# A change to a kernel

A Trainium2 kernel in raw Bass. Each change is traced through the code before it is run; then its result is given, and at the end why.

## The inputs

The reference program's inputs, by name, type and shape:

~~~text
L0_attn_hidden_states: float32 [2, 1024, 512]
L0_attn_Wq: float32 [384, 512]
L0_attn_Wk: float32 [384, 512]
L0_attn_Wv: float32 [384, 512]
L0_attn_Wo: float32 [512, 384]
L0_attn_Wb: float32 [6, 512]
L0_attn_Wa: float32 [6, 512]
L0_attn_Wg: float32 [384, 512]
L0_attn_conv_q: float32 [384, 4]
L0_attn_conv_k: float32 [384, 4]
L0_attn_conv_v: float32 [384, 4]
L0_attn_o_norm_w: float32 [64]
L0_attn_A_log: float32 [6]
L0_attn_dt_bias: float32 [6]
L0_ffn_gate_W_packed: int32 [4096, 256]
L0_ffn_gate_scales: float32 [4096, 16]
L0_ffn_up_W_packed: int32 [4096, 256]
L0_ffn_up_scales: float32 [4096, 16]
L0_ffn_down_W_packed: int32 [512, 2048]
L0_ffn_down_scales: float32 [512, 128]
L1_attn_wq_d: float32 [512, 64]
L1_attn_wkv_d: float32 [512, 64]
L1_attn_wq_u: float32 [64, 256]
L1_attn_wk_u: float32 [64, 256]
L1_attn_wv_u: float32 [64, 512]
L1_attn_wo: float32 [512, 512]
L1_ffn_w_gate: float32 [512, 2048]
L1_ffn_w_up: float32 [512, 2048]
L1_ffn_w_down: float32 [2048, 512]
~~~

## The kernel

This version passes the check below. Parts that the changes do not touch are left out, as marked.

~~~python
from contextlib import ExitStack
import numpy as np
import concourse.bass as bass
from concourse import mybir
F32 = mybir.dt.float32
F32R = mybir.dt.float32r
F16 = mybir.dt.float16
BF16 = mybir.dt.bfloat16
I32 = mybir.dt.int32
ALU = mybir.AluOpType
ACT = mybir.ActivationFunctionType
AX = mybir.AxisListType
P = 128
BATCH, SEQ, DIM = 2, 1024, 512
TOKENS = BATCH * SEQ
TILES = TOKENS // P
KT = DIM // P
TB = 512
# ... lines 19 to 21 left out
class Scope:
    def __init__(self, nc, prefix):
        self.nc, self.prefix, self.stack, self.sems = nc, prefix, ExitStack(), []
# ... lines 25 to 32 left out
    def sb(self, name, shape, dt=F32):
        return self.stack.enter_context(self.nc.sbuf_tensor(f"{self.prefix}_{name}", shape, dt))
    def ps(self, name, shape, dt=F32):
        return self.stack.enter_context(self.nc.psum_tensor(f"{self.prefix}_{name}", shape, dt))
    def sem(self, name):
        self.sems.append(self.nc.alloc_semaphore(name=f"{self.prefix}_{name}"))
        return self.sems[-1]
    def block(self):
        return self.stack.enter_context(self.nc.Block())
def matmul3(pe, out, w_hi, w_lo, x_hi, x_lo, start, stop):
    pe.matmul(out, w_hi, x_hi, start=start, stop=False)
    pe.matmul(out, w_hi, x_lo, start=False, stop=False)
    return pe.matmul(out, w_lo, x_hi, start=False, stop=stop)
# ... lines 46 to 55 left out
        normed = s.sb("normed", [P, 2, DIM])
        turned = [s.ps(f"turned{b}", [P, KT, P]) for b in range(2)]
        stats_done, moments, rstd_done = s.sem("stats_done"), s.sem("moments"), s.sem("rstd_done")
        const_ready = s.sem("const_ready")
        normed_done, turned_done = s.sem("normed_done"), s.sem("turned_done")
        hi_done, lo_done = s.sem("hi_done"), s.sem("lo_done")
        block = s.block()
        @block.gpsimd
        def _(pool):
            pool.memset(power[:], -0.5).then_inc(const_ready, 1)
            pool.wait_ge(const_ready, 1)
            pool.wait_ge(moments, 7)
            pool.tensor_tensor(rstd[:], var[:], power[:], ALU.pow).then_inc(rstd_done, 1)
# ... lines 69 to 90 left out
            def low(i, b):
                dve.wait_ge(hi_done, i + 1)
                cols = bass.ts(i, P)
                dve.tensor_tensor(feat_lo[:, :, cols], turned[b][:], feat_hi[:, :, cols].bitcast(F32),
                                  ALU.subtract).then_inc(lo_done, 1)
# ... lines 96 to 101 left out
        def _(pe):
            pe.sem_inc(turned_done, 2)
            with pe.Fori(0, TILES // 2) as i:
                for b in range(2):
                    pe.wait_ge(normed_done, 2 * i + b + 1)
                    pe.wait_ge(lo_done, 2 * i + b + 1)
                    for kt in range(KT):
                        last = pe.transpose(turned[b][:, kt, :], normed[:, b, feature_tiles(kt)], ident[:])
                    last.then_inc(turned_done, 1)
        @block.scalar
        def _(act):
            with act.Fori(0, TILES // 2) as i:
                for b in range(2):
                    act.wait_ge(turned_done, 2 * i + b + 3)
                    act.copy(feat_hi[:, :, bass.ts(2 * i + b, P)], turned[b][:]).then_inc(hi_done, 1)
# ... lines 117 to 124 left out
        scale = s.sb("scale", [P, FP4_COLS])
# ... lines 126 to 136 left out
        loaded = s.sem("loaded")
# ... lines 138 to 143 left out
        block = s.block()
# ... lines 145 to 286 left out
            def body(it, last):
                for t in range(STEPS):
                    n = STEPS * it + t
                    if not (last and t == STEPS - 1):
                        nxt = t + 1
                        gate_up(n + 1, 2 * it + nxt // BLOCKS, (nxt // BLOCKS) % 2, nxt % BLOCKS)
                    down(n, t // BLOCKS, t)
# ... lines 294 to 298 left out
KEY = HEADS0 * HEAD_DIM0
CT = KEY // P
CHUNK = P
CHUNKS = SEQ // CHUNK
BH = BATCH * HEADS0
# ... lines 304 to 310 left out
    return np.ascontiguousarray(np.stack([np.asarray(m, np.float32) for m in out], 1))
# ... lines 312 to 322 left out
        arrived = s.sem("arrived")
# ... lines 324 to 327 left out
        block = s.block()
        @block.sync
        def _(sp):
            sp.dma_start(taps[:], conv_w.rearrange("p i t -> p (i t)")).then_inc(arrived, 16)
            for tile in range(CT):
                for q in range(3):
                    if tile:
                        sp.wait_ge(w_lo_done, 3 * (tile - 1) + q + 1)
                    sp.dma_start(w32[q][:], w_qkv[tile, q]).then_inc(arrived_w[q], 16)
        @block.gpsimd
        def _(pool):
            pool.memset(padded[:, :, 0:CONV - 1], 0.0).then_inc(zeroed, 1)
# ... lines 340 to 414 left out
        rows = s.sb("rows", [P, KEY + 2 * HEADS0])
# ... lines 416 to 420 left out
        arrived = s.sem("arrived")
# ... lines 422 to 425 left out
        block = s.block()
        @block.sync
        def _(sp):
            sp.dma_start(w32[:], w_gate.rearrange("k p n -> p k n")).then_inc(arrived, 16)
            sp.dma_start(rows[:], head_rows.partition_broadcast(P)).then_inc(arrived, 16)
        @block.gpsimd
        def _(pool):
            with pool.Fori(0, TILES // 2) as i:
                for b in range(2):
                    pool.wait_ge(product_done, 2 * i + b + 1)
                    cols = bass.ts(2 * i + b, P)
                    pool.tensor_copy(tile_hi[:, b], feat_hi[:, :, cols]).then_inc(tiled, 1)
                    pool.tensor_copy(tile_lo[:, b], feat_lo[:, :, cols]).then_inc(tiled, 1)
# ... lines 439 to 499 left out
def delta_rule(nc, stream, ident, mask, hidden, qkv, beta, decay, w_out):
    with Scope(nc, "dr") as s:
# ... lines 502 to 519 left out
        att = s.sb("att", [P, BH, P])
# ... lines 521 to 528 left out
        arrived, residual_in = s.sem("arrived"), s.sem("residual_in")
# ... lines 530 to 532 left out
        turned, sums_done, dlog_done, fm_turned, kk_done, qk_done, t0_turned = (
            s.sem(x) for x in ("turned", "sums_done", "dlog_done", "fm_turned", "kk_done", "qk_done", "t0_turned"))
        y_ps, z_ps, w_ps, u_ps, o_ps, state_ps, o_turned, out_ps = (
            s.sem(x) for x in ("y_ps", "z_ps", "w_ps", "u_ps", "o_ps", "state_ps", "o_turned", "out_ps"))
# ... lines 537 to 539 left out
        summed, normed, scaled, small, a_done, att_done, tt_done, y_done, t_done = (
            s.sem(x) for x in ("summed", "normed", "scaled", "small", "a_done", "att_done", "tt_done", "y_done", "t_done"))
# ... lines 542 to 544 left out
        block = s.block()
# ... lines 546 to 566 left out
        def _(sp):
            sp.dma_start(w32, w_out.rearrange("(k p) n -> p k n", p=P)).then_inc(arrived, 16)
            with sp.Fori(0, CHUNKS) as c:
                for b in range(BATCH):
                    sp.wait_ge(gated, 2 * c + b + 1)
                    rows = hidden[bass.ds((b * CHUNKS + c) * P, P), :]
                    sp.dma_start(stream[:, tile_of(b, c), :], rows).then_inc(residual_in, 16)
# ... lines 574 to 639 left out
        def _(dve):
# ... lines 641 to 644 left out
            with dve.Fori(0, CHUNKS) as c:
# ... lines 646 to 724 left out
                for b in range(BATCH):
                    dve.wait_ge(out_ps, 2 * c + b + 1)
                    row = stream[:, tile_of(b, c), :]
                    bank = banks[(7, 0)[b]][:].rearrange("p (o n) -> p o n", o=1)
                    dve.tensor_tensor(row, row, bank, ALU.add).then_inc(written, 1)
        @block.tensor
        def _(pe):
            pe.wait_ge(w_lo_done, 1)
            pe.wait_ge(const_done, 2)
            with pe.Fori(0, CHUNKS) as c:
# ... lines 735 to 761 left out
                for kind, done in ((0, kk_done), (1, qk_done)):
                    pe.wait_ge(fm_done, 6 * c + 6)
                    for i in (0, 1, 2, 3, 4, 5, 6, 7, 8, 10, 9, 11):
                        b, h = divmod(i, HEADS0)
                        bank, col = (i % 2, i // 2) if i < 8 else (2, i - 8)
# ... lines 767 to 780 left out
                for level in range(LEVELS):
# ... lines 782 to 793 left out
                    for f in range(FOURS):
                        pe.wait_ge(y_done, FOURS * (LEVELS * c + level) + f + 1)
                        for j in range(4):
                            i = 4 * f + j
                            cols = slice(j * P, (j + 1) * P)
# ... lines 799 to 839 left out
                for b in range(BATCH):
# ... lines 841 to 844 left out
                    last.then_inc(out_ps, 1)
# ... lines 846 to 855 left out
HEADS1, HALF, HEAD_DIM1, LATENT = 16, 16, 32, 64
QUAD = 4
QUADS = HEADS1 // QUAD
QTILES = SEQ // P
STACK = 4 * HALF
def latents(nc, feat_hi, feat_lo, w_down, w_value, lat_hi, lat_lo, values):
    with Scope(nc, "lat") as s:
        wd32 = s.sb("wd32", [P, KT, P])
        wv32 = s.sb("wv32", [P, DIM])
        wd_hi, wd_lo = s.sb("wd_hi", [P, KT, P], F32R), s.sb("wd_lo", [P, KT, P], F32R)
        wv_hi, wv_lo = s.sb("wv_hi", [P, DIM], F32R), s.sb("wv_lo", [P, DIM], F32R)
        lat_ps = [s.ps(f"lat{b}", [P, TB]) for b in range(2)]
        val_ps = [s.ps(f"val{b}", [P, DIM]) for b in range(2)]
        arrived = s.sem("arrived")
        w_hi_done, w_lo_done = s.sem("w_hi_done"), s.sem("w_lo_done")
        lat_done, val_done = s.sem("lat_done"), s.sem("val_done")
        hi_done, lo_done = s.sem("hi_done"), s.sem("lo_done")
# ... lines 873 to 878 stand in the diff
            sp.dma_start(wv32[KV, :], w_value).then_inc(arrived, 16)
        @block.scalar
        def _(act):
            act.wait_ge(arrived, 32)
            act.copy(wd_hi[:], wd32[:]).then_inc(w_hi_done, 1)
            act.copy(wv_hi[KV, :], wv32[KV, :]).then_inc(w_hi_done, 1)
            for b in range(BLOCKS):
                act.wait_ge(lat_done, b + 1)
# ... lines 887 to 893 stand in the diff
            dve.wait_ge(w_hi_done, 2)
            dve.tensor_tensor(wd_lo[:], wd32[:], wd_hi[:].bitcast(F32), ALU.subtract).then_inc(w_lo_done, 1)
            dve.tensor_tensor(wv_lo[KV, :], wv32[KV, :], wv_hi[KV, :].bitcast(F32),
                              ALU.subtract).then_inc(w_lo_done, 1)
            for b in range(BLOCKS):
                dve.wait_ge(hi_done, b + 1)
                cols = slice(b * TB, (b + 1) * TB)
                dve.tensor_tensor(lat_lo[:, cols], lat_ps[b % 2][:], lat_hi[:, cols].bitcast(F32),
# ... lines 902 to 909 stand in the diff
            pe.wait_ge(w_lo_done, 2)
            for b in range(BLOCKS):
                if b >= 2:
                    pe.wait_ge(lo_done, b - 1)
                cols = slice(b * TB, (b + 1) * TB)
                for kt in range(KT):
                    last = matmul3(pe, lat_ps[b % 2][:], wd_hi[:, kt, :], wd_lo[:, kt, :],
                                   feat_hi[:, kt, cols], feat_lo[:, kt, cols], kt == 0, kt == KT - 1)
                last.then_inc(lat_done, 1)
            for i in range(TILES):
                if i % SUB == 0:
                    pe.wait_ge(lo_done, i // SUB + 1)
                if i >= 2:
                    pe.wait_ge(val_lo_done, i - 1)
# ... lines 924 to 1143 stand in the diff
        w32 = s.sb("w32", [P, kts, DIM])
        w_hi, w_lo = s.sb("w_hi", [P, kts, DIM], F32R), s.sb("w_lo", [P, kts, DIM], F32R)
        source = s.sb("source", [P, 2, width])
        x_hi, x_lo = s.sb("x_hi", [P, 2, kts, P], F32R), s.sb("x_lo", [P, 2, kts, P], F32R)
        turned = [s.ps(f"turned{b}", [P, kts, P]) for b in range(2)]
        out_ps = [s.ps(f"out{b}", [P, DIM]) for b in range(2)]
        arrived, w_hi_done, w_lo_done = s.sem("arrived"), s.sem("w_hi_done"), s.sem("w_lo_done")
        source_done, turned_done = s.sem("source_done"), s.sem("turned_done")
        hi_done, lo_done, out_done, added = (s.sem(x) for x in ("hi_done", "lo_done", "out_done", "added"))
        block = s.block()
        @block.sync
        def _(sp):
# ... lines 1156 to 1165 stand in the diff
            act.copy(w_hi[:], w32[:]).then_inc(w_hi_done, 1)
            with act.Fori(0, TILES // 2) as i:
                for b in range(2):
                    act.wait_ge(turned_done, 2 * i + b + 3)
                    act.wait_ge(out_done, 2 * i + b + 1)
                    act.copy(x_hi[:, b], turned[b][:]).then_inc(hi_done, 1)
        @block.vector
        def _(dve):
            dve.wait_ge(w_hi_done, 1)
            dve.tensor_tensor(w_lo[:], w32[:], w_hi[:].bitcast(F32), ALU.subtract).then_inc(w_lo_done, 1)
            dve.sem_inc(lo_done, 2)
            dve.sem_inc(added, 2)
            with dve.Fori(0, TILES // 2) as i:
                for b in range(2):
                    dve.wait_ge(hi_done, 2 * i + b + 1)
                    dve.tensor_tensor(x_lo[:, b], turned[b][:], x_hi[:, b].bitcast(F32),
                                      ALU.subtract).then_inc(lo_done, 1)
                for b in range(2):
                    dve.wait_ge(out_done, 2 * i + b + 3)
                    tile = stream[:, bass.ds(2 * i + b, 1), :]
                    dve.tensor_tensor(tile, tile, out_ps[b][:], ALU.add).then_inc(added, 1)
        @block.tensor
        def _(pe):
            pe.sem_inc(turned_done, 2)
            pe.sem_inc(out_done, 2)
            pe.wait_ge(w_lo_done, 1)
            with pe.Fori(0, TILES // 2) as i:
                for b in range(2):
                    pe.wait_ge(source_done, 2 * i + b + 1)
                    pe.wait_ge(lo_done, 2 * i + b + 1)
                    for k in range(kts):
                        last = pe.transpose(turned[b][:, k, :], source[:, b, k * P:(k + 1) * P], ident[:])
                    last.then_inc(turned_done, 1)
                for b in range(2):
                    pe.wait_ge(lo_done, 2 * i + b + 3)
                    pe.wait_ge(added, 2 * i + b + 1)
                    for k in range(kts):
                        last = matmul3(pe, out_ps[b][:], x_hi[:, b, k, :], x_lo[:, b, k, :],
# ... lines 1204 to 1220 stand in the diff
def sparse_feed_forward(nc, stream, feat_hi, feat_lo, weights):
    with Scope(nc, "sp") as s:
        WIDE = 4 * DIM
        staged = [s.sb(f"staged{b}", [P, WIDE]) for b in range(2)]
        w_hi = [s.sb(f"w_hi{q}", [P, WIDE], F32R) for q in range(3)]
        w_lo = [s.sb(f"w_lo{q}", [P, WIDE], F32R) for q in range(3)]
        silu = s.sb("silu", [P, 2, TB])
        hidden = s.sb("hidden", [P, 4, TB])
        size = s.sb("size", [P, 4, TB])
        beats = s.sb("beats", [P, 6, TB], BF16)
        wins = s.sb("wins", [P, 4, TB], BF16)
        h_hi = s.sb("h_hi", [P, 4, TB], F32R)
        h_lo = s.sb("h_lo", [P, 4, TB], F32R)
        gate_ps = [s.ps(f"gate{b}", [P, TB]) for b in range(2)]
        up_ps = [s.ps(f"up{b}", [P, TB]) for b in range(2)]
        down_ps = [s.ps(f"down{b}", [P, DIM]) for b in range(SUB)]
        arrived = [s.sem(f"arrived{q}") for q in range(3)]
# ... lines 1238 to 1243 left out
        block = s.block()
        @block.sync
        def _(sp):
            def load(group, part, slot):
                sp.dma_start(staged[slot][:], weights[bass.ds(group, 1), part, :, :]
                             .rearrange("g p c -> (g p) c")).then_inc(arrived[part], 16)
# ... lines 1250 to 1261 left out
        def _(dve):
# ... lines 1263 to 1269 left out
            def add(n, tb):
# ... lines 1271 to 1274 left out
            def body(g, first, last):
# ... lines 1276 to 1318 left out
        def _(act):
# ... lines 1320 to 1323 left out
            def body(g, last):
# ... lines 1325 to 1351 left out
        def _(pe):
            pe.sem_inc(down_done, SUB)
            def gate_up(n, g, tb):
                pe.wait_ge(w_hi_done, 3 * g + 2)
                pe.wait_ge(w_lo_done, 3 * g + 2)
                cols = slice(tb * TB, (tb + 1) * TB)
# ... lines 1358 to 1380 left out
            def body(g, last):
                for tb in range(BLOCKS):
                    n = BLOCKS * g + tb
                    nxt = tb + 1
                    if not (last and nxt == BLOCKS):
                        gate_up(n + 1, g + nxt // BLOCKS, nxt % BLOCKS)
                    down(n, g, tb)
# ... lines 1388 to 1394 left out
        stream = s.sb("stream", [P, TILES, DIM])
        ident = s.sb("ident", [P, P])
        arrived, stored = s.sem("arrived"), s.sem("stored")
# ... lines 1398 to 1401 left out
                def _(sp):
                    sp.dma_start(stream[:], hidden.rearrange("(i p) d -> p i d", p=P)).then_inc(arrived, 16)
                    sp.dma_start(ident[:], ident_in).then_inc(arrived, 16)
                    sp.dma_start(mask[:], masks_in).then_inc(arrived, 16)
                    sp.wait_ge(arrived, 48)
# ... lines 1407 to 1418 left out
            def _(sp):
                sp.dma_start(out.rearrange("(i p) d -> p i d", p=P), stream[:]).then_inc(stored, 16)
                sp.wait_ge(stored, 16)
def rotary_tables():
    inverse = (1.0 / 10000.0 ** (np.arange(0, HALF, 2, dtype=np.float32) / HALF)).astype(np.float32)
# ... lines 1424 to 1453 left out
        at = slice(side * LATENT, (side + 1) * LATENT)
        for which, cols in enumerate((w, w[..., swapped])):
# ... lines 1456 to 1486 left out
~~~

## The check

Each version is built for the chip and then run in the instruction-level simulator with its race detector on. The run must end, and the outputs must be finite and agree with the reference within bounds. A version can fail by a data race, a semaphore race, a deadlock, NaN or inf, wrong values, a read of memory that it has not written, or a refusal by the build. The simulator fills memory that was never written with NaN and refuses most reads of bytes that still belong to an earlier tile.

## Change 1, to the kernel above

~~~diff
--- before.py
+++ after.py
@@ -873,6 +873,9 @@
         val_hi_done, val_lo_done = s.sem("val_hi_done"), s.sem("val_lo_done")
         block = s.block()
         KV = slice(LATENT, 2 * LATENT)
+        def values_of(i, half):
+            b, tile = divmod(i, QTILES)
+            return values[:, QUADS * b:QUADS * (b + 1), tile, :, half * HEAD_DIM1:(half + 1) * HEAD_DIM1]
         @block.sync
         def _(sp):
             sp.dma_start(wd32[:], w_down.rearrange("(k p) n -> p k n", p=P)).then_inc(arrived, 16)
@@ -887,7 +890,7 @@
                 act.copy(lat_hi[:, b * TB:(b + 1) * TB], lat_ps[b % 2][:]).then_inc(hi_done, 1)
             for i in range(TILES):
                 act.wait_ge(val_done, i + 1)
-                act.copy(values[:, i, :, 0, :], val_ps[i % 2][:].rearrange("p (h d) -> p h d", h=HEADS1))\
+                act.copy(values_of(i, 0), val_ps[i % 2][:].rearrange("p (q h d) -> p q h d", q=QUADS, h=QUAD))\
                    .then_inc(val_hi_done, 1)
         @block.vector
         def _(dve):
@@ -902,8 +905,8 @@
                                   ALU.subtract).then_inc(lo_done, 1)
             for i in range(TILES):
                 dve.wait_ge(val_hi_done, i + 1)
-                dve.tensor_tensor(values[:, i, :, 1, :], val_ps[i % 2][:].rearrange("p (h d) -> p h d", h=HEADS1),
-                                  values[:, i, :, 0, :].bitcast(F32), ALU.subtract).then_inc(val_lo_done, 1)
+                dve.tensor_tensor(values_of(i, 1), val_ps[i % 2][:].rearrange("p (q h d) -> p q h d", q=QUADS, h=QUAD),
+                                  values_of(i, 0).bitcast(F32), ALU.subtract).then_inc(val_lo_done, 1)
         @block.tensor
         def _(pe):
             pe.wait_ge(w_hi_done, 2)
@@ -924,220 +927,330 @@
                 cols = slice(i * P, (i + 1) * P)
                 matmul3(pe, val_ps[i % 2][:], lat_hi[KV, cols], lat_lo[KV, cols], wv_hi[KV, :], wv_lo[KV, :],
                         True, True).then_inc(val_done, 1)
-def softmax_heads(nc, ident, lat_hi, lat_lo, values, w_up, cos_sin, mixed):
-    with Scope(nc, "att") as s:
-        wu32 = s.sb("wu32", [P, 2 * P])
-        wu_hi, wu_lo = s.sb("wu_hi", [P, 2 * P], F32R), s.sb("wu_lo", [P, 2 * P], F32R)
+def rotated_heads(nc, lat_hi, lat_lo, w_up, cos_sin, rotated):
+    with Scope(nc, "rot") as s:
+        wu32 = s.sb("wu32", [P, QUADS, 2 * P])
+        wu_hi, wu_lo = s.sb("wu_hi", [P, QUADS, 2 * P], F32R), s.sb("wu_lo", [P, QUADS, 2 * P], F32R)
         tables = s.sb("tables", [P, 2, SEQ])
-        rot_hi, rot_lo = s.sb("rot_hi", [P, SEQ], F32R), s.sb("rot_lo", [P, SEQ], F32R)
-        q_stack = [s.sb(f"q_stack{b}", [P, SEQ], F32R) for b in range(2)]
-        k_stack = [s.sb(f"k_stack{b}", [P, SEQ], F32R) for b in range(2)]
-        head_values = s.sb("head_values", [P, 2, QTILES, 2 * HEAD_DIM1], F32R)
-        probs = s.sb("probs", [P, 2, SEQ])
-        part = probs
-        rot = part[:, 0, :]
-        pt_hi, pt_lo = s.sb("pt_hi", [P, 2, QTILES, P], F32R), s.sb("pt_lo", [P, 2, QTILES, P], F32R)
-        neg_max, total, inverse = s.sb("neg_max", [P, 4]), s.sb("total", [P, 4]), s.sb("inverse", [P, 4])
-        high_part = s.sb("high_part", [P, 2, HEAD_DIM1])
-        scores = [s.ps(f"scores{b}", [P, 2, TB]) for b in range(2)]
-        turned = [s.ps(f"turned{b}", [P, 4, P]) for b in range(2)]
-        out_ps = [s.ps(f"out{b}", [P, 2 * HEAD_DIM1]) for b in range(2)]
-        arrived = s.sem("arrived")
-        quad_arrived = s.sem("quad_arrived")
-        wu_hi_done, wu_lo_done = s.sem("wu_hi_done"), s.sem("wu_lo_done")
+        part = s.sb("part", [P, 2, SEQ])
+        rot = s.sb("rot", [P, 2, SEQ])
+        rot_hi, rot_lo = s.sb("rot_hi", [P, 2, SEQ], F32R), s.sb("rot_lo", [P, 2, SEQ], F32R)
+        product = [s.ps(f"product{b}", [P, 2, TB]) for b in range(4)]
+        arrived, wu_hi_done, wu_lo_done = s.sem("arrived"), s.sem("wu_hi_done"), s.sem("wu_lo_done")
         proj_done, part_done, rot_done = s.sem("proj_done"), s.sem("part_done"), s.sem("rot_done")
         rot_hi_done, rot_lo_done = s.sem("rot_hi_done"), s.sem("rot_lo_done")
-        stacked = [s.sem(f"stacked{b}") for b in range(2)]
-        score_done, max_done, exp_done = s.sem("score_done"), s.sem("max_done"), s.sem("exp_done")
-        turned_done, hi_done, lo_done = s.sem("turned_done"), s.sem("hi_done"), s.sem("lo_done")
-        out_done, inverse_done, high_part_done, normed = (s.sem(x) for x in ("out_done", "inverse_done", "high_part_done", "normed"))
-        values_ready = s.sem("values_ready")
+        stored = [s.sem(f"stored{x}") for x in range(2)]
         block = s.block()
-        TPI = QUAD * QTILES
-        STACK_DMAS = 2 * 2 * 4
         def passes(engine, body):
             with engine.Fori(0, BATCH) as b:
-                with engine.Fori(0, QUADS) as quad:
+                for quad in range(QUADS):
                     body(QUADS * b + quad, b, quad)
         @block.sync
         def _(sp):
+            sp.dma_start(wu32[:], w_up.rearrange("q p n -> p q n")).then_inc(arrived, 16)
             sp.dma_start(tables[:], cos_sin).then_inc(arrived, 16)
-            sp.sem_inc(stacked[1], 16 * STACK_DMAS)
-            def stack(n, pair):
-                for j in (2 * pair, 2 * pair + 1):
-                    for m in range(4):
-                        rows = slice((j % 2) * STACK + m * HALF, (j % 2) * STACK + (m + 1) * HALF)
-                        for first, dst, low in ((0, q_stack[pair], m >= 2), (LATENT, k_stack[pair], m % 2)):
-                            src = (rot_lo if low else rot_hi)[first + j * HALF:first + (j + 1) * HALF, :]
-                            sp.dma_start(dst[rows, :].bitcast(F32), src.bitcast(F32)).then_inc(stacked[pair], 16)
+            for x in range(2):
+                sp.sem_inc(stored[x], 32)
+            for n in range(BATCH * QUADS):
+                for which, half, done in ((0, rot_hi, rot_hi_done), (1, rot_lo, rot_lo_done)):
+                    sp.wait_ge(done, n + 1)
+                    sp.dma_start(rotated[n, which], half[:, n % 2, :].bitcast(F32)).then_inc(stored[n % 2], 16)
+            for x in range(2):
+                sp.wait_ge(stored[x], 32 * BATCH * QUADS // 2 + 32)
+        @block.tensor
+        def _(pe):
+            pe.sem_inc(proj_done, 4)
+            pe.wait_ge(wu_lo_done, 1)
             def body(n, b, quad):
-                sp.wait_ge(wu_lo_done, n + 1)
-                sp.dma_start(wu32[:], w_up[bass.ds(quad, 1), :, :].rearrange("q p n -> (q p) n")).then_inc(quad_arrived, 16)
-                sp.wait_ge(rot_lo_done, n + 1)
-                sp.wait_ge(score_done, TPI * n + TPI // 2)
-                stack(n, 0)
-                sp.wait_ge(score_done, TPI * n + TPI)
-                stack(n, 1)
-            passes(sp, body)
+                for x in range(2):
+                    pe.wait_ge(part_done, 2 * n + x + 1)
+                    bank = product[2 * (quad % 2) + x]
+                    for half in range(2):
+                        cols = bass.ds(b * SEQ + half * TB, TB)
+                        last = matmul3(pe, bank[:, half, :], wu_hi[:, quad, x * P:(x + 1) * P],
+                                       wu_lo[:, quad, x * P:(x + 1) * P], lat_hi[:, cols], lat_lo[:, cols], True, True)
+                    last.then_inc(proj_done, 1)
+            passes(pe, body)
+        @block.vector
+        def _(dve):
+            dve.wait_ge(wu_hi_done, 1)
+            dve.tensor_tensor(wu_lo[:], wu32[:], wu_hi[:].bitcast(F32), ALU.subtract).then_inc(wu_lo_done, 1)
+            dve.sem_inc(part_done, 4)
+            def body(n, b, quad):
+                for x in range(2):
+                    dve.wait_ge(proj_done, 2 * n + x + 5)
+                    dve.wait_ge(rot_done, n + 1)
+                    dve.tensor_tensor(part[:, x, :], product[2 * (quad % 2) + x][:].rearrange("p a t -> p (a t)"),
+                                      tables[:, x, :], ALU.mult).then_inc(part_done, 1)
+                dve.wait_ge(rot_hi_done, n + 1)
+                dve.tensor_tensor(rot_lo[:, quad % 2, :], rot[:, quad % 2, :], rot_hi[:, quad % 2, :].bitcast(F32),
+                                  ALU.subtract).then_inc(rot_lo_done, 1)
+            passes(dve, body)
         @block.gpsimd
         def _(pool):
+            pool.sem_inc(rot_done, 1)
             def body(n, b, quad):
-                for j in range(QUAD):
-                    pool.wait_ge(out_done, TPI * n + QTILES * (j + 1))
-                    src = values[:, bass.ts(b, QTILES), bass.ds(QUAD * quad + j, 1), :, :]
-                    pool.tensor_copy(head_values[:, j % 2, :, :].rearrange("p t (a d) -> p t a d", a=2),
-                                     src.rearrange("p t h a d -> p t (h a) d")).then_inc(values_ready, 1)
+                pool.wait_ge(part_done, 2 * n + 6)
+                pool.wait_ge(stored[quad % 2], 32 * (QUADS // 2 * b + quad // 2) + 32)
+                pool.tensor_tensor(rot[:, quad % 2, :], part[:, 0, :], part[:, 1, :], ALU.add).then_inc(rot_done, 1)
             passes(pool, body)
         @block.scalar
         def _(act):
+            act.wait_ge(arrived, 32)
+            act.copy(wu_hi[:], wu32[:]).then_inc(wu_hi_done, 1)
+            def body(n, b, quad):
+                act.wait_ge(rot_done, n + 2)
+                act.copy(rot_hi[:, quad % 2, :], rot[:, quad % 2, :]).then_inc(rot_hi_done, 1)
+            passes(act, body)
+OUT_ROWS = 2 * HEAD_DIM1 + 1
+OUT_COLS = OUT_ROWS + 1
+LOW_POOL = 640
+AHEAD = QTILES + 2
+def softmax_heads(nc, ident, values, rotated, mixed):
+    with Scope(nc, "att") as s:
+        q_stack = [s.sb(f"q_stack{j}", [P, SEQ], F32R) for j in range(QUAD)]
+        k_stack = [s.sb(f"k_stack{j}", [P, SEQ], F32R) for j in range(QUAD)]
+        top = [s.sb(f"top{b}", [P, STACK + QTILES]) for b in range(2)]
+        head_values = s.sb("head_values", [P, 2, QTILES, OUT_COLS], F32R)
+        probs = s.sb("probs", [P, 2, SEQ])
+        p_hi, p_lo = s.sb("p_hi", [P, 2, SEQ], F32R), s.sb("p_lo", [P, 2, SEQ], F32R)
+        out_t = s.sb("out_t", [P, 2, TB])
+        inverse = s.sb("inverse", [P, QTILES])
+        parts = s.sb("parts", [P, 2, QTILES, HEAD_DIM1])
+        q_scores, k_scores = s.ps("q_scores", [P, 2, TB]), s.ps("k_scores", [P, 2, TB])
+        out_ps = [s.ps(f"out{b}", [P, TB]) for b in range(2)]
+        turned = s.ps("turned", [P, 2, TB])
+        loaded = [s.sem(f"loaded{j}") for j in range(QUAD)]
+        ones_done = s.sem("ones_done")
+        a_done, max_done, top_turned, top_done = (s.sem(x) for x in ("a_done", "max_done", "top_turned", "top_done"))
+        b_done, exp_done, hi_done, lo_dve, lo_pool = (s.sem(x) for x in ("b_done", "exp_done", "hi_done", "lo_dve", "lo_pool"))
+        values_ready, out_done, copied_act, copied_dve = (s.sem(x) for x in ("values_ready", "out_done", "copied_act", "copied_dve"))
+        out_turned, inverse_done, parts_done, mixed_done = (s.sem(x) for x in ("out_turned", "inverse_done", "parts_done", "mixed_done"))
+        block = s.block()
+        PASSES = BATCH * QUADS
+        T = QTILES
+        TOP = slice(STACK, STACK + T)
+        def passes(engine, body):
+            body(0, True, False)
+            with engine.Fori(1, PASSES - 1) as n:
+                body(n, False, False)
+            body(PASSES - 1, False, True)
+        @block.sync
+        def _(sp):
+            for n in range(PASSES):
+                for j in range(QUAD):
+                    if n:
+                        sp.wait_ge(b_done, T * (QUAD * (n - 1) + j + 1))
+                    for first, dst, which, copies in ((0, q_stack[j], 0, 0), (0, q_stack[j], 1, 0),
+                                                      (LATENT, k_stack[j], 0, P * SEQ), (LATENT, k_stack[j], 1, P * SEQ)):
+                        at = rotated[n, 0 if copies else which, first + HALF * j:first + HALF * (j + 1), :]
+                        src = bass.AP(tensor=at.tensor, offset=at.offset, ap=[[copies, 2], [SEQ, HALF], [1, SEQ]])
+                        rows = slice(which * STACK // 2, (which + 1) * STACK // 2)
+                        sp.dma_start(dst[rows, :].bitcast(F32), src).then_inc(loaded[j], 16)
+        @block.gpsimd
+        def _(pool):
+            def values_of(n, j, buffer):
+                pool.tensor_copy(head_values[:, buffer, :, 0:2 * HEAD_DIM1],
+                                 values[:, bass.ds(n, 1), :, j, :].rearrange("p o t d -> p (o t) d"))\
+                    .then_inc(values_ready, 1)
+            def low(n, j, t):
+                at = T * (QUAD * n + j) + t
+                pool.wait_ge(hi_done, at + 1)
+                pool.tensor_tensor(p_lo[:, t % 2, 0:LOW_POOL], probs[:, t % 2, 0:LOW_POOL],
+                                   p_hi[:, t % 2, 0:LOW_POOL].bitcast(F32), ALU.subtract).then_inc(lo_pool, 1)
+            def add_parts(n, j):
+                g = QUAD * n + j
+                pool.wait_ge(parts_done, 2 * g + 2)
+                dst = mixed[:, bass.ds(n, 1), :, HEAD_DIM1 * j:HEAD_DIM1 * (j + 1)].rearrange("p o t d -> p (o t) d")
+                pool.tensor_tensor(dst, parts[:, 0], parts[:, 1], ALU.add).then_inc(mixed_done, 1)
+            def body(n, first, last):
+                for j in range(QUAD):
+                    g = QUAD * n + j
+                    for t in range(T):
+                        low(n, j, t)
+                        if t == 1 and not (last and j == QUAD - 1):
+                            if not (first and j == 0):
+                                pool.wait_ge(out_done, T * g)
+                            values_of(n + (j + 1) // QUAD, (j + 1) % QUAD, (j + 1) % 2)
+                        if t == 4 and not (first and j == 0):
+                            add_parts(n + (j - 1) // QUAD, (j - 1) % QUAD)
+            values_of(0, 0, 0)
+            passes(pool, body)
+            add_parts(PASSES - 1, QUAD - 1)
+        @block.scalar
+        def _(act):
             act.preload_act_table(ACT.Exp)
-            act.sem_inc(exp_done, 4)
-            def weights(n, quad):
-                act.wait_ge(proj_done, 2 * n + 2)
-                act.wait_ge(quad_arrived, 16 * n + 16)
-                act.copy(wu_hi[:], wu32[:]).then_inc(wu_hi_done, 1)
-            def exps(n, t):
-                at = TPI * n + t
-                act.wait_ge(max_done, at + 1)
-                act.wait_ge(turned_done, 2 * (at + 1))
-                act.wait_ge(inverse_done, at + 1)
-                act.activation(probs[:, t % 2, :], scores[t % 2][:], ACT.Exp, bias=neg_max[:, t % 4:t % 4 + 1],
-                               accum_out=total[:, t % 4:t % 4 + 1]).then_inc(exp_done, 1)
-            def highs(n, t):
-                at = TPI * n + t
-                act.wait_ge(out_done, at + QTILES * 2 - 1)
-                for half in range(2):
-                    act.wait_ge(turned_done, 2 * at + half + 5)
-                    act.copy(pt_hi[:, t % 2, 4 * half:4 * half + 4, :], turned[half][:]).then_inc(hi_done, 1)
-            def body(n, b, quad):
-                weights(n, quad)
-                act.wait_ge(rot_done, n + 1)
-                act.wait_ge(stacked[1], 16 * STACK_DMAS * (n + 1))
-                act.copy(rot_hi[:], rot).then_inc(rot_hi_done, 1)
-                for t in range(TPI):
-                    exps(n, t)
-                    if t:
-                        highs(n, t - 1)
-                highs(n, TPI - 1)
+            def copy_out(g, first):
+                act.wait_ge(out_done, T * (g + 1))
+                if not first:
+                    act.wait_ge(out_turned, g)
+                act.copy(out_t[0:OUT_COLS, 0, :], out_ps[0][0:OUT_COLS, :]).then_inc(copied_act, 1)
+            def body(n, first, last):
+                for j in range(QUAD):
+                    g = QUAD * n + j
+                    for t in range(T):
+                        at = T * g + t
+                        early = first and j == 0
+                        act.wait_ge(b_done, at + 1)
+                        if not (early and t < 2):
+                            act.wait_ge(lo_dve, at - 1)
+                            act.wait_ge(lo_pool, at - 1)
+                        act.activation(probs[:, t % 2, :], k_scores[:], ACT.Exp).then_inc(exp_done, 1)
+                        if t == 1 and not early:
+                            copy_out(g - 1, first and j == 1)
+                        act.wait_ge(exp_done, at + 1)
+                        if not (early and t < 2):
+                            act.wait_ge(out_done, at - 1)
+                        act.copy(p_hi[:, t % 2, :], probs[:, t % 2, :]).then_inc(hi_done, 1)
             passes(act, body)
+            copy_out(QUAD * PASSES - 1, False)
         @block.vector
         def _(dve):
-            dve.sem_inc(inverse_done, 4)
-            dve.sem_inc(lo_done, 2)
-            dve.sem_inc(normed, 2)
-            def maxima(n, t):
-                at = TPI * n + t
-                dve.wait_ge(score_done, at + TPI + 1)
-                dve.wait_ge(exp_done, at + 1)
-                dve.tensor_reduce(neg_max[:, t % 4:t % 4 + 1], scores[t % 2][:], AX.XY, ALU.max,
+            ones = probs[:, 0, :]
+            dve.memset(ones, 1.0).then_inc(ones_done, 1)
+            for b in range(2):
+                dve.memset(top[b][:], 0.0).then_inc(ones_done, 1)
+            dve.wait_ge(ones_done, 3)
+            for j in range(QUAD):
+                dve.tensor_copy(k_stack[j][TOP, :], ones[TOP, :]).then_inc(ones_done, 1)
+            extra = head_values[:, :, :, 2 * HEAD_DIM1:].rearrange("p b t x -> p (b t) x")
+            dve.tensor_copy(extra, ones[:, 0:4 * T].rearrange("p (t x) -> p t x", x=2)).then_inc(ones_done, 1)
+            def maximum(g, buffer, t, first):
+                if t == 0 and not first:
+                    dve.wait_ge(top_turned, g - 1)
+                dve.wait_ge(a_done, T * g + t + 1)
+                dve.tensor_reduce(top[buffer][:, STACK + t:STACK + t + 1], q_scores[:], AX.XY, ALU.max,
                                   negate=True).then_inc(max_done, 1)
-            def lows(n, t):
-                at = TPI * n + t
-                for half in range(2):
-                    dve.wait_ge(hi_done, 2 * at + half + 1)
-                    dve.tensor_tensor(pt_lo[:, t % 2, 4 * half:4 * half + 4, :], turned[half][:],
-                                      pt_hi[:, t % 2, 4 * half:4 * half + 4, :].bitcast(F32),
-                                      ALU.subtract).then_inc(lo_done, 1)
-                dve.wait_ge(exp_done, at + 5)
-                dve.reciprocal(inverse[:, t % 4:t % 4 + 1], total[:, t % 4:t % 4 + 1]).then_inc(inverse_done, 1)
-            def normalise_out(n, b, quad, t):
-                at = TPI * n + t
-                dve.wait_ge(out_done, at + 2 * QTILES + 1)
-                dve.wait_ge(inverse_done, at + 5)
-                dve.wait_ge(normed, at + 1)
-                scale = inverse[:, t % 4:t % 4 + 1]
-                dve.tensor_scalar(high_part[:, t % 2, :], out_ps[t % 2][:, 0:HEAD_DIM1], scale, None,
-                                  ALU.mult).then_inc(high_part_done, 1)
-                dve.wait_ge(high_part_done, at + 1)
-                j, tile = t // QTILES, t % QTILES
-                dst = mixed[:, bass.ds(QTILES * b + tile, 1), bass.ds(P * quad + HEAD_DIM1 * j, HEAD_DIM1)]
-                dve.scalar_tensor_tensor(out=dst, in0=out_ps[t % 2][:, HEAD_DIM1:], scalar=scale,
-                                         in1=high_part[:, t % 2, :], op0=ALU.mult, op1=ALU.add).then_inc(normed, 1)
-            def body(n, b, quad):
-                dve.wait_ge(wu_hi_done, n + 1)
-                dve.tensor_tensor(wu_lo[:], wu32[:], wu_hi[:].bitcast(F32),
-                                  ALU.subtract).then_inc(wu_lo_done, 1)
+            def spread_top(g, j):
+                dve.wait_ge(top_turned, g + 1)
+                tile = turned[TOP, 0, 0:P].unsqueeze(1).broadcast_to([T, T, P])
+                own = ident[TOP, TOP].unsqueeze(2).broadcast_to([T, T, P])
+                dve.tensor_tensor(q_stack[j][TOP, :].rearrange("r (t q) -> r t q", t=T), tile, own,
+                                  ALU.mult).then_inc(top_done, 1)
+            def low(at, buffer):
+                dve.wait_ge(hi_done, at + 1)
+                dve.tensor_tensor(p_lo[:, buffer, LOW_POOL:], probs[:, buffer, LOW_POOL:],
+                                  p_hi[:, buffer, LOW_POOL:].bitcast(F32), ALU.subtract).then_inc(lo_dve, 1)
+            def copy_out(g, first):
+                dve.wait_ge(out_done, T * (g + 1))
+                if not first:
+                    dve.wait_ge(out_turned, g)
+                dve.tensor_copy(out_t[0:OUT_COLS, 1, :], out_ps[1][0:OUT_COLS, :]).then_inc(copied_dve, 1)
+            def normalise_out(g, first):
+                dve.wait_ge(out_turned, g + 1)
+                out = turned[:, :, 0:T // 2 * OUT_COLS].rearrange("p a (t d) -> p a t d", d=OUT_COLS)
+                by_tile = "p (a t) d -> p a t d"
+                if not first:
+                    dve.wait_ge(parts_done, 2 * g)
+                    dve.wait_ge(mixed_done, g)
+                dve.reciprocal(inverse[:].rearrange("p (a t) -> p a t", a=2), out[:, :, :, OUT_ROWS - 1])\
+                   .then_inc(inverse_done, 1)
+                dve.wait_ge(inverse_done, g + 1)
+                spread = inverse[:].unsqueeze(2).broadcast_to([P, T, HEAD_DIM1]).rearrange(by_tile, a=2)
                 for x in range(2):
-                    dve.wait_ge(proj_done, 2 * n + x + 3)
-                    dve.tensor_tensor(part[:, x, :], scores[x][:].rearrange("p a t -> p (a t)"), tables[:, x, :],
-                                      ALU.mult).then_inc(part_done, 1)
-                dve.wait_ge(part_done, 2 * n + 2)
-                dve.tensor_tensor(rot, part[:, 0, :], part[:, 1, :], ALU.add).then_inc(rot_done, 1)
-                dve.wait_ge(rot_hi_done, n + 1)
-                dve.tensor_tensor(rot_lo[:], rot, rot_hi[:].bitcast(F32), ALU.subtract).then_inc(rot_lo_done, 1)
-                maxima(n, 0)
-                for t in range(TPI):
-                    if t + 1 < TPI:
-                        maxima(n, t + 1)
-                    if t:
-                        lows(n, t - 1)
-                    if t >= 2:
-                        normalise_out(n, b, quad, t - 2)
-                lows(n, TPI - 1)
-                normalise_out(n, b, quad, TPI - 2)
-                normalise_out(n, b, quad, TPI - 1)
-            dve.sem_inc(wu_lo_done, 1)
-            dve.wait_ge(arrived, 16)
+                    dve.tensor_tensor(parts[:, x].rearrange(by_tile, a=2),
+                                      out[:, :, :, HEAD_DIM1 * x:HEAD_DIM1 * (x + 1)], spread,
+                                      ALU.mult).then_inc(parts_done, 1)
+            def body(n, first, last):
+                for j in range(QUAD):
+                    g = QUAD * n + j
+                    early = first and j == 0
+                    for t in range(T):
+                        if not (early and t == 0):
+                            low(T * g + t - 1, (t - 1) % 2)
+                        ahead, tile = divmod(t + AHEAD, T)
+                        if t == 1 and not early:
+                            copy_out(g - 1, first and j == 1)
+                        if not (last and j + ahead >= QUAD):
+                            maximum(g + ahead, (j + ahead) % 2, tile, first and j + ahead < 2)
+                        if t == 3 and not early:
+                            normalise_out(g - 1, first and j == 1)
+                        if t == 6 and not (last and j == QUAD - 1):
+                            spread_top(g + 1, (j + 1) % QUAD)
+            for t in range(T):
+                maximum(0, 0, t, True)
+            spread_top(0, 0)
+            for t in range(AHEAD - T):
+                maximum(1, 1, t, True)
             passes(dve, body)
+            low(T * QUAD * PASSES - 1, 1)
+            copy_out(QUAD * PASSES - 1, False)
+            normalise_out(QUAD * PASSES - 1, False)
         @block.tensor
         def _(pe):
-            pe.sem_inc(score_done, TPI)
-            pe.sem_inc(out_done, 2 * QTILES)
-            pe.sem_inc(turned_done, 4)
-            pe.sem_inc(proj_done, 2)
-            def score(n, t):
-                at = TPI * n + t
-                j, tile = t // QTILES, t % QTILES
-                if t % (2 * QTILES) == 0:
-                    pair = j // 2
-                    pe.wait_ge(stacked[pair], 16 * STACK_DMAS * (n + 1 + pair))
-                if t >= 2:
-                    pe.wait_ge(exp_done, at + 3)
-                rows = slice((j % 2) * STACK, (j % 2 + 1) * STACK)
+            pe.wait_ge(ones_done, 3 + QUAD + 1)
+            def query_scores(g, n, j, t, first):
+                if t == 0:
+                    pe.wait_ge(loaded[j], 64 * (n + 1))
+                if not (first and t == 0):
+                    pe.wait_ge(max_done, T * g + t)
                 for half in range(2):
-                    last = pe.matmul(scores[t % 2][:, half, :], q_stack[j // 2][rows, tile * P:(tile + 1) * P],
-                                     k_stack[j // 2][rows, half * TB:(half + 1) * TB], start=True, stop=True)
-                last.then_inc(score_done, 1)
-            def turn(n, t):
-                at = TPI * n + t
-                pe.wait_ge(exp_done, at + 5)
+                    last = pe.matmul(q_scores[:, half, :], q_stack[j][0:STACK, t * P:(t + 1) * P],
+                                     k_stack[j][0:STACK, half * TB:(half + 1) * TB], start=True, stop=True)
+                last.then_inc(a_done, 1)
+            def turn_top(g, buffer, first):
+                pe.wait_ge(max_done, T * (g + 1))
+                if not first:
+                    pe.wait_ge(parts_done, 2 * (g - 1))
+                pe.transpose(turned[0:STACK + T, 0, 0:P], top[buffer][:], ident[:]).then_inc(top_turned, 1)
+            def key_scores(g, j, t, first):
+                if t == 0:
+                    pe.wait_ge(top_done, g + 1)
+                if not (first and t == 0):
+                    pe.wait_ge(exp_done, T * g + t)
                 for half in range(2):
-                    pe.wait_ge(lo_done, 2 * at + half + 1)
-                    for k in range(4):
-                        at_key = (4 * half + k) * P
-                        last = pe.transpose(turned[half][:, k, :], probs[:, t % 2, at_key:at_key + P], ident[:])
-                    last.then_inc(turned_done, 1)
-            def output(n, t):
-                at = TPI * n + t
-                j = t // QTILES
-                if t % QTILES == 0:
-                    pe.wait_ge(values_ready, QUAD * n + j + 1)
-                pe.wait_ge(lo_done, 2 * at + 4)
-                pe.wait_ge(normed, at + 1)
-                for k in range(QTILES):
-                    for half in (pt_hi, pt_lo):
-                        last = pe.matmul(out_ps[t % 2][:], half[:, t % 2, k, :], head_values[:, j % 2, k, :],
-                                         start=(k == 0 and half is pt_hi), stop=(k == QTILES - 1 and half is pt_lo))
+                    last = pe.matmul(k_scores[:, half, :], k_stack[j][0:STACK + T, t * P:(t + 1) * P],
+                                     q_stack[j][0:STACK + T, half * TB:(half + 1) * TB], start=True, stop=True)
+                last.then_inc(b_done, 1)
+            def output(g, buffer, t, first):
+                at = T * g + t
+                if t == 0:
+                    pe.wait_ge(values_ready, g + 1)
+                    if not first:
+                        pe.wait_ge(copied_act, g)
+                        pe.wait_ge(copied_dve, g)
+                pe.wait_ge(hi_done, at + 1)
+                pe.wait_ge(lo_dve, at + 1)
+                pe.wait_ge(lo_pool, at + 1)
+                for which, part in enumerate((p_hi, p_lo)):
+                    for half in range(2):
+                        last = pe.matmul(out_ps[half][0:OUT_COLS, :], head_values[:, buffer, t, :],
+                                         part[:, t % 2, half * TB:(half + 1) * TB],
+                                         start=(t == 0 and which == 0), stop=(t == T - 1 and which == 1))
                 last.then_inc(out_done, 1)
-            def body(n, b, quad):
-                pe.wait_ge(wu_lo_done, n + 2)
-                for x in range(2):
-                    for half in range(2):
-                        cols = bass.ds(b * SEQ + half * TB, TB)
-                        last = matmul3(pe, scores[x][:, half, :], wu_hi[:, x * P:(x + 1) * P],
-                                       wu_lo[:, x * P:(x + 1) * P], lat_hi[:, cols], lat_lo[:, cols], True, True)
-                    last.then_inc(proj_done, 1)
-                pe.wait_ge(part_done, 2 * n + 2)
-                score(n, 0)
-                score(n, 1)
-                for t in range(TPI):
-                    if t + 2 < TPI:
-                        score(n, t + 2)
-                    turn(n, t)
-                    if t:
-                        output(n, t - 1)
-                output(n, TPI - 1)
+            def turn_out(g):
+                pe.wait_ge(copied_act, g + 1)
+                pe.wait_ge(copied_dve, g + 1)
+                for t in range(T):
+                    half, at = divmod(t, T // 2)
+                    last = pe.transpose(turned[:, half, at * OUT_COLS:(at + 1) * OUT_COLS],
+                                        out_t[0:OUT_COLS, half, at * P:(at + 1) * P], ident[0:OUT_COLS, 0:OUT_COLS])
+                last.then_inc(out_turned, 1)
+            def body(n, first, last):
+                for j in range(QUAD):
+                    g = QUAD * n + j
+                    early = first and j == 0
+                    for t in range(T):
+                        ahead, tile = divmod(t + AHEAD, T)
+                        if not (last and j + ahead >= QUAD):
+                            query_scores(g + ahead, n + (j + ahead) // QUAD, (j + ahead) % QUAD, tile, False)
+                        if t == 6 and not (last and j == QUAD - 1):
+                            turn_top(g + 1, (j + 1) % 2, early)
+                        if not (last and j == QUAD - 1 and t == T - 1):
+                            key_scores(g + (t + 1) // T, (j + (t + 1) // T) % QUAD, (t + 1) % T, False)
+                        if not (early and t == 0):
+                            output(g + (t - 1) // T, (j + (t - 1) // T) % 2, (t - 1) % T, early)
+                        if t == 2 and not early:
+                            turn_out(g - 1)
+            for t in range(T):
+                query_scores(0, 0, 0, t, True)
+            turn_top(0, 0, True)
+            for t in range(AHEAD - T):
+                query_scores(1, 0, 1, t, False)
+            key_scores(0, 0, 0, True)
             passes(pe, body)
+            output(QUAD * PASSES - 1, 1, T - 1, False)
+            turn_out(QUAD * PASSES - 1)
 def project_out(nc, prefix, stream, ident, mixed, w_out, width):
     kts = width // P
     with Scope(nc, prefix) as s:
@@ -1156,10 +1269,14 @@
             sp.dma_start(w32[:], w_out.rearrange("(k p) n -> p k n", p=P)).then_inc(arrived, 16)
         @block.gpsimd
         def _(pool):
-            with pool.Fori(0, TILES // 2) as i:
-                for b in range(2):
-                    pool.wait_ge(turned_done, 2 * i + b + 1)
-                    pool.tensor_copy(source[:, b, :], mixed[:, bass.ds(2 * i + b, 1), :]).then_inc(source_done, 1)
+            with pool.Fori(0, BATCH) as sequence:
+                with pool.Fori(0, QTILES // 2) as pair:
+                    for b in range(2):
+                        tile = 2 * pair + b
+                        pool.wait_ge(turned_done, QTILES * sequence + tile + 1)
+                        src = mixed[:, bass.ts(sequence, QUADS), bass.ds(tile, 1), :].rearrange("p q o d -> p (q o) d")
+                        pool.tensor_copy(source[:, b, :].rearrange("p (q d) -> p q d", q=QUADS), src)\
+                            .then_inc(source_done, 1)
         @block.scalar
         def _(act):
             act.wait_ge(arrived, 16)
@@ -1204,17 +1321,19 @@
                                        w_hi[:, k, :], w_lo[:, k, :], k == 0, k == kts - 1)
                     last.then_inc(out_done, 1)
 def latent_attention(nc, stream, ident, w_down, w_value, w_up, cos_sin, w_out):
+    rotated = nc.dram_tensor("rotated", (BATCH * QUADS, 2, P, SEQ), F32).ap()
     with Scope(nc, "la") as keep:
-        lat_hi, lat_lo = keep.sb("lat_hi", [P, TOKENS], F32R), keep.sb("lat_lo", [P, TOKENS], F32R)
-        with Scope(nc, "lav") as kv:
-            values = kv.sb("values", [P, TILES, HEADS1, 2, HEAD_DIM1], F32R)
+        values = keep.sb("values", [P, BATCH * QUADS, QTILES, QUAD, 2 * HEAD_DIM1], F32R)
+        with Scope(nc, "lal") as l:
+            lat_hi, lat_lo = l.sb("lat_hi", [P, TOKENS], F32R), l.sb("lat_lo", [P, TOKENS], F32R)
             with Scope(nc, "laf") as f:
                 feat_hi, feat_lo = f.sb("feat_hi", [P, KT, TOKENS], F32R), f.sb("feat_lo", [P, KT, TOKENS], F32R)
                 normalise(nc, "n1a", stream, ident, feat_hi, feat_lo, feature_tiles_plain)
                 latents(nc, feat_hi, feat_lo, w_down, w_value, lat_hi, lat_lo, values)
-            mixed = kv.sb("mixed", [P, TILES, DIM])
-            softmax_heads(nc, ident, lat_hi, lat_lo, values, w_up, cos_sin, mixed)
-            project_out(nc, "po1", stream, ident, mixed, w_out, DIM)
+            rotated_heads(nc, lat_hi, lat_lo, w_up, cos_sin, rotated)
+        mixed = keep.sb("mixed", [P, BATCH * QUADS, QTILES, QUAD * HEAD_DIM1])
+        softmax_heads(nc, ident, values, rotated, mixed)
+        project_out(nc, "po1", stream, ident, mixed, w_out, DIM)
 SPARSE_HIDDEN = 2048
 SPARSE_GROUP = 4 * P
 SPARSE_GROUPS = SPARSE_HIDDEN // SPARSE_GROUP
~~~

### Trace

1. Hunks in order.
- `values_of` and two hunks in `latents`: `values` becomes [P, 8, 8, 4, 64]; ScalarE writes columns 0:32, VectorE 32:64.
- New `rotated_heads`: `wu32`, `part`, `rot`, `rot_hi`, `rot_lo`, four `product` PSUM tiles, `stored[0..1]`, DRAM `rotated`.
- New `softmax_heads`: stacks loaded from `rotated`; `top`, `out_t`, `parts`; PSUM `q_scores`, `k_scores`, `out_ps`, `turned`.
- `project_out`: nested loop, new `mixed` layout.
- `latent_attention`: scopes reordered.

2. Layouts. `values_of(9, 0)` is `values[:, 4:8, 1, :, 0:32]`, shape [P, 4, 4, 32], matching `p q h d`. In `project_out`, `QTILES * sequence + tile + 1` runs 1..16, as `2 * i + b + 1` did; `src` is [P, 4, 128], head-major.

3. Space. `rotated_heads` PSUM: 4 × 2 = 8 banks. `softmax_heads` PSUM: 2 + 2 + 2 + 2 = 8 banks. Its SBUF in KiB: stacks 32, `head_values` 4.1, `probs` 8, `p_hi`/`p_lo` 16, `out_t` 4, `parts` 2, `values` 32, `mixed` 32, `stream` 32; about 163. The first phase keeps `values`, `lat_*` and `feat_*` at their old sizes. `mixed` is allocated in `keep` after scope `lal` has closed.

4. `rotated_heads`, `product` and `part`. PE pass n, x waits `part_done` ≥ 2n+x+1 with 4 preloaded, so real increment 2(n−2)+x+1: the VectorE read of the same bank two passes earlier. VectorE waits `proj_done` ≥ 2n+x+5, its own pass. It overwrites `part` after `rot_done` ≥ n+1, the GpSimd add of pass n−1. GpSimd waits `part_done` ≥ 2n+6, both products of pass n. `tables` is covered through `arrived` 32 → `wu_hi_done`.

5. `rot`, `rot_hi`, `rot_lo` reuse. GpSimd waits `stored[quad % 2]` ≥ 32·(2b + quad//2) + 32: 32 for n=0 and 1, 64 for n=2, 128 for n=7. For n=2 this needs both stores of pass 0, which followed `rot_lo_done` 1. The stores of pass 2 depend on this add, so no later DMA fills the count. The final wait is 32·8//2+32 = 160 = 32 + 4·32.

6. Can a preloading `sem_inc` and a real increment from different engines meet one wait? `stored[x]` is preloaded by SP and raised afterwards by DMAs that SP issues. At n=0 the wait for 32 can only be met by the preload, since every store depends on that add. `rot_done`, `part_done` and `proj_done` are each raised by one engine only.

7. Stack loads. Each destination has 32 rows. Q gets hi, hi, lo, lo (`copies` 0, a repeated source, which the Trainium skill, "DMA: Bandwidth & Descriptors", allows). K starts at `rotated[n, 0]` with step P·SEQ, giving hi, lo, hi, lo. Four DMAs give 64 per pass on `loaded[j]`. Reload waits `b_done` ≥ 8·(g−4+1), the last `key_scores` of the earlier head. On PE, `key_scores(g−4, 7)` is issued at (g−4, t=6). `query_scores(g, 0)` is issued at (g−2, t=6), because `divmod(16, 8)` = (2, 0). No cycle arises. The read of `rotated` follows SP's wait for 160 on the same engine.

8. Score chain. `query_scores(g, t)` waits `max_done` ≥ 8g+t, the reduce of the previous tile in `q_scores`. At (g, t) both engines handle head g+1, tile t+2 for t ≤ 5. `turn_top(g+1)` at t=6 needs `max_done` 8(g+2), issued by VectorE at t=5. PE first issues `query_scores(g+2, 0)`, needing the same count. `spread_top(g+1)` at VectorE t=6 precedes `key_scores(g+1, 0)` at PE t=7. `maximum(g+2, 0)` waits `top_turned` ≥ g+1, the transpose that last read that `top` buffer.

9. Is PSUM `turned` shared safely? `turn_top(g+1)` waits `parts_done` ≥ 2g, the end of `normalise_out(g−1)` at VectorE (g, t=3). `turn_out(g−1)` at (g, t=2) follows `key_scores(g, 0)`, which waited `top_done` ≥ g+1, so `spread_top(g)` has finished its read. The previous `normalise_out(g−2)` is covered by `turn_top(g)`. The first case, `turn_top(1)` without a wait, follows `key_scores(0, 0)` and `top_done` 1. For the last head, `turn_out(31)` has no `turn_top(32)` before it, and `normalise_out(30)` reads `turned`. It waits `copied_dve` ≥ 32; that copy comes later on the VectorE queue, and `normalise_out(30)` ran at (31, t=3). PE also waits `lo_dve`, which is raised by later VectorE instructions. The Trainium skill, "PSUM — Partial Sum Buffer", gives the VectorE queue as strict FIFO; this is the only order here.

10. `probs` and the `ones` alias. The `ones` copies end at `ones_done` 3+4+1 = 8; PE waits 8 before any score, and the first Exp waits `b_done`. Exp at `at` waits `lo_dve`, `lo_pool` ≥ at−1, the readers of tile at−2. The `p_hi` copy waits `out_done` ≥ at−1, and `p_lo` writers inherit it through `hi_done`. `output(at−2)` is issued at PE step at−1, after `key_scores(at)`, which needs `exp_done` ≥ at. ScalarE supplies that one step earlier.

11. Output chain. `output(g−1, 7)` is issued at (g, t=0). `copy_out(g−1)` on ScalarE sits at t=1 after Exp(8g+1), which needs `key_scores(g, 1)` from PE t=0, `lo_dve` ≥ 8g from VectorE t=0 and `lo_pool` ≥ 8g. VectorE t=1 runs `low(8g)` and then `copy_out`. PE t=1 runs `key_scores(g, 2)` and then `output(g, 0)`, waiting for both copies. PE t=1 `query_scores` needs VectorE t=0's maximum only. The two copies read different banks. `normalise_out(g−1)` waits `mixed_done` ≥ g−1, from GpSimd (g−1, t=4). GpSimd `add_parts(g−1)` at t=4 needs VectorE t=3, which needs `turn_out` at PE t=2. `values_of` for head g+1 waits `out_done` ≥ 8g, the end of head g−1 in that buffer.

12. Unwritten reads. `top` columns 0:64 are zeroed. `k_stack[TOP]` holds ones. `q_stack[j][TOP]` is written by `spread_top` before `key_scores`; `query_scores` reads 0:64 only. `head_values` columns 64, 65 are 16×2 = 32 = 4·T ones. `normalise_out` reads 264 columns per half, all written by four transposes of 66. `spread_top` reads one PSUM and one SBUF input, both from partition 64.

13. Values. Row r of `q_stack[TOP]` holds −max of tile r on its own queries and zero elsewhere, so the ones add −max per query. The float32r rounding of −max is equal for all keys of a query and cancels in the division by column 64. The sum uses the same `p_hi` + `p_lo`.

14. Operands. Contraction over 72 partitions and 66 output rows both start at partition 0. Transposes land at offsets of 264 bytes, element-aligned, within 1056 bytes of one bank. Accumulation groups use separate banks. Register-indexed GpSimd access patterns stay at three dimensions. Any further builder rule for float32r with these sizes cannot be decided here; the Trainium skill does not say.

15. No counted wait fails and no cycle appears. The riskiest access is `turn_out(31)` overwriting `turned`, closed by `pe.wait_ge(copied_dve, g + 1)` behind `normalise_out(30)` on the VectorE queue. Remaining risk lies in a build refusal or a strict detector reading. The forecast is a pass.

Verdict before the run: it passes the check (chance of passing: 62 in 100).

### Result

The version passed the check.

## Why change 1 passed

A near version failed with a data race:

~~~text
RaceCondition: Serialization hazard (Pool instruction with Q7 core 4 writing SBUF partitions 64-79 then Pool instruction with Q7 core 0 writing SBUF partitions 64-79): the earlier instruction is Pool instruction #152 and engine Pool is only synchronized with Pool instructions through #150 when the current instruction issues; two Q7 cores both reading, or both writing, the same 16 SBUF partitions at the same time can corrupt data and hang the Pool engine (seen on trn2 hardware). Make the Pool engine wait for the earlier instruction's completion before it issues the current one.
Earlier instruction:
[cut]
~~~

From that version to this one:

~~~diff
--- before.py
+++ after.py
@@ -1050,9 +1050,4 @@
         @block.gpsimd
         def _(pool):
-            for b in range(2):
-                pool.memset(top[b][:], 0.0).then_inc(ones_done, 1)
-            for j in range(QUAD):
-                pool.memset(k_stack[j][TOP, :].bitcast(F32), 1.0).then_inc(ones_done, 1)
-            pool.memset(head_values[:, :, :, 2 * HEAD_DIM1:].bitcast(F32), 1.0).then_inc(ones_done, 1)
             def values_of(n, j, buffer):
                 pool.tensor_copy(head_values[:, buffer, :, 0:2 * HEAD_DIM1],
@@ -1112,5 +1107,13 @@
         @block.vector
         def _(dve):
-            dve.wait_ge(ones_done, 2)
+            ones = probs[:, 0, :]
+            dve.memset(ones, 1.0).then_inc(ones_done, 1)
+            for b in range(2):
+                dve.memset(top[b][:], 0.0).then_inc(ones_done, 1)
+            dve.wait_ge(ones_done, 3)
+            for j in range(QUAD):
+                dve.tensor_copy(k_stack[j][TOP, :], ones[TOP, :]).then_inc(ones_done, 1)
+            extra = head_values[:, :, :, 2 * HEAD_DIM1:].rearrange("p b t x -> p (b t) x")
+            dve.tensor_copy(extra, ones[:, 0:4 * T].rearrange("p (t x) -> p t x", x=2)).then_inc(ones_done, 1)
             def maximum(g, buffer, t, first):
                 if t == 0 and not first:
@@ -1176,5 +1179,5 @@
         @block.tensor
         def _(pe):
-            pe.wait_ge(ones_done, 2 + QUAD + 1)
+            pe.wait_ge(ones_done, 3 + QUAD + 1)
             def query_scores(g, n, j, t, first):
                 if t == 0:
~~~

The tightest place was the setup of constants in `softmax_heads`. The near version did it on GpSimd: memsets of `top[b][:]` from partition 0, `pool.memset(k_stack[j][TOP, :].bitcast(F32), 1.0)` from partition 64, then `head_values` from partition 0 again, with no wait between them. Q7 cores are counted from the operand's start partition, so core 0 writes 64–71 for `TOP` (`slice(64, 72)`), and core 4 writes 64–79 for a full-height operand. The message names "core 4 ... then ... core 0", so the pair is a memset of `top` followed by a `k_stack` memset, the only removed Pool instruction that starts at partition 64. The earlier one is #152 with Pool synchronized through #150, which fits the second memset, that of `top[1]`. The rule comes from the message: two cores both writing the same 16 partitions at once can corrupt data and hang Pool. The operands here are different tensors. The Trainium skill, "GPSIMD Engine Reference", agrees that consecutive Pool instructions are no barrier between cores.

This version moves the setup to VectorE. `dve.wait_ge(ones_done, 3)` orders the three memsets before the copies that read `ones`. `pe.wait_ge(ones_done, 3 + QUAD + 1)`, which is 8, holds every matmul, and through `b_done` the first Exp into `probs`. The Pool instructions left there (`values_of`, `low`, `add_parts`) all start at partition 0, so each core keeps its own 16 partitions. Behaviour on a chip: not run.

The trace in hindsight. Steps 10 and 12 came closest, checking the `ones_done` count of 8 and the writers, but no step checked the start partitions of Pool operands, the near version's fault. Step 9 is false at "this is the only order here": a semaphore chain through Pool also orders `normalise_out(30)` before `turn_out(31)`. Pool's `add_parts(30)` waits `parts_done` ≥ 62, Pool's later `low` raises `lo_pool`, and `output(31, 7)` waits `lo_pool` ≥ 256 before `turn_out(31)`. Step 3 is false at `values` 32: 8·8·4·64 four-byte elements are 64 KiB, so the sum is about 195, not 163; the pass shows that it fits. Step 5 is wrong that both stores of pass 0 followed `rot_lo_done` 1: the `rot_hi` store waits only `rot_hi_done`, and the count of 64 still holds through the `rot_lo` store. The pass settles step 14's doubt about float32r sizes for the build.

To carry over. When a change adds back-to-back GpSimd compute instructions, compare their operands' start partitions.
